# A change to a kernel

A Trainium2 kernel in Tile. Each change is traced through the code before it is run; then its result is given, and at the end why.

## The inputs

From the reference program:

~~~python
kernel_name = 'mk_adj_resnorm_d2_adj_64_d89787'
def setup_inputs(seed: int = 0):
    np.random.seed(seed)
    _w = jnp.asarray
    def _rec_inputs():
        import jax
        import jax.numpy as jnp
        _gk = jax.random.key(seed)
        x = -0.0002928 + 1 * jax.random.normal(jax.random.fold_in(_gk, 1), (8, 2048, 64), jnp.float32)
        _a = jax.random.bernoulli(jax.random.fold_in(_gk, 2), 0.00195312, (2048, 2048))
        _a = jnp.logical_or(_a, jnp.swapaxes(_a, -1, -2))
        _a = jnp.logical_or(_a, jnp.eye(2048, dtype=bool))
        _af = _a.astype(jnp.float32)
        _af = _af / jnp.maximum(_af.sum(-1, keepdims=True), 1.0)
        adj = _af
        return x, adj
    x, adj = _rec_inputs()
    def _L0_gnn_setup():
        import jax, jax.numpy as jnp
        import numpy as np
        key = jax.random.key(seed)
        ks = jax.random.split(key, 5)
        B, N, IN, OUT, K, D = (32, 2048, 64, 64, 3, 16)
        x = jax.random.normal(ks[0], (B, N, IN), dtype=jnp.float32)
        A = jax.random.uniform(ks[1], (N, N), dtype=jnp.float32)
        A = A / jnp.sum(A, axis=-1, keepdims=True)
        embedding = jax.random.normal(ks[2], (N, D), dtype=jnp.float32) * 0.3
        weight = jax.random.normal(ks[3], (D, K, IN, OUT), dtype=jnp.float32) * 0.1
        bias = jax.random.normal(ks[4], (D, OUT), dtype=jnp.float32) * 0.1
        return {'x': x, 'A': A, 'embedding': embedding, 'weight': weight, 'bias': bias}
    _L0_gnn_all = _L0_gnn_setup()
    _L0_gnn_in = {k: v for k, v in _L0_gnn_all.items() if k in ('embedding', 'weight', 'bias', )}
    del _L0_gnn_all
    def _L1_gnn_setup():
        import jax, jax.numpy as jnp
        import numpy as np
        B, N, IN_SIZE, K, OUT = (32, 2048, 64, 2, 64)
        NUM_MATRICES = 2 * K + 1
        key = jax.random.key(seed)
        k1, k2, k3, k4 = jax.random.split(key, 4)
        inputs_and_state = jax.random.normal(k1, (B, N, IN_SIZE), dtype=jnp.float32)
        support0 = jax.random.uniform(k2, (N, N), dtype=jnp.float32) / N
        support1 = jax.random.uniform(k3, (N, N), dtype=jnp.float32) / N
        fan_in, fan_out = (IN_SIZE * NUM_MATRICES, OUT)
        std = 1.414 * np.sqrt(2.0 / (fan_in + fan_out))
        weight = jax.random.normal(k4, (fan_in, fan_out), dtype=jnp.float32) * std
        bias = jnp.zeros((OUT,), dtype=jnp.float32)
        return {'inputs_and_state': inputs_and_state, 'support0': support0, 'support1': support1, 'weight': weight, 'bias': bias}
    _L1_gnn_all = _L1_gnn_setup()
    _L1_gnn_in = {k: v for k, v in _L1_gnn_all.items() if k in ('weight', 'bias', )}
    del _L1_gnn_all
    return {
        "x": x,
        "adj": adj,
        "L0_gnn_embedding": _L0_gnn_in["embedding"],
        "L0_gnn_weight": _L0_gnn_in["weight"],
        "L0_gnn_bias": _L0_gnn_in["bias"],
        "L1_gnn_weight": _L1_gnn_in["weight"],
        "L1_gnn_bias": _L1_gnn_in["bias"],
    }
~~~

## The kernel

This version passes the check below. Parts that the changes do not touch are left out, as marked.

~~~python
from contextlib import ExitStack
from itertools import chain
import concourse.bass as bass
import concourse.tile as tile
from concourse import mybir
from concourse.masks import make_identity
from concourse._compat import with_exitstack
F32 = mybir.dt.float32
F32R = mybir.dt.float32r
BF16 = mybir.dt.bfloat16
I32 = mybir.dt.int32
AF = mybir.ActivationFunctionType
ALU = mybir.AluOpType
AX = mybir.AxisListType
PSUM = bass.MemoryType.PSUM
P = 128
B, N, C = 8, 2048, 64
NT = N // P
D = 16
DG = 4
EPS = 1e-5
FIRST = 8
HL = 8
RAW = 5
WARM = 12
SLOTS = 3
SPLIT = 4096.0
def rows(adj, t):
    h, j = divmod(t, NT // 2)
    return adj[h, :, :, j * P : (j + 1) * P].rearrange("k m n -> m k n")
@with_exitstack
def pattern(
# ... lines 33 to 35 left out
    xT: bass.AP,
    adj: bass.AP,
    diag: bass.AP,
    rcols: bass.AP,
# ... lines 40 to 44 left out
):
    nc = tc.nc
    def pool(stack, name, bufs, **kw):
        return stack.enter_context(tc.tile_pool(name=name, bufs=bufs, **kw))
# ... lines 49 to 62 left out
    def bank(name):
        return psum.tile([P, 2, 512], F32, tag="ps", name=name)
    z0 = [z0pool.tile([P, B * C], F32, tag=f"z0_{k}", name=f"z0_{k}") for k in range(NT)]
    z1 = keep.tile([P, NT, B * C], F32, tag="z1", name="z1")
    z2 = keep.tile([P, NT, B * C], F32, tag="z2", name="z2")
    z = [z0, [z1[:, t, :] for t in range(NT)], [z2[:, t, :] for t in range(NT)]]
    def bc(s, t):
        return z[s][t].rearrange("p (b c) -> p b c", c=C)
    rcol = keep.tile([P, NT], F32, tag="rcol", name="rcol")
    equal = keep.tile([P, 5 * NT], F32, tag="equal", name="equal")
    nonzero = keep.tile([P, 2 * NT], F32, tag="nonzero", name="nonzero")
    eps = keep.tile([P, 1], F32, tag="eps", name="eps")
    root = work.tile([P, B], F32, tag="ln_s", name="root")[:, :1]
    part = keep.tile([P, B], F32, tag="part", name="part")
    rrow = rowpool.tile([P, N], F32, tag="rrow", name="rrow")
    ident = keep.tile([P, P], F32, tag="ident", name="ident")
    pack_sb = const.tile([P, NT * D], F32, tag="pack", name="pack_sb")
    emb_sb = pack_sb[:, : NT * D].rearrange("p (t d) -> p t d", d=D)
    bias1 = keep.tile([P, C], F32, tag="bias1", name="bias1")
    ebias = const.tile([P, NT, C], F32, tag="ebias", name="ebias")
    w_high, w_low, w_mixed = w_parts = [
        [const.tile([P, D, C], F32R, tag=f"{part}{k}", name=f"{part}{k}") for k in range(3)] for part in ("wh", "wl", "wm")
    ]
    v = keep.tile([P, 3, C], F32, tag="v", name="v")
    def load(q, to, src):
        return tc.keep_in_program_order(q.dma_start(out=to, in_=src))
    in_order = []
    def ordered(ins):
        if in_order:
            tc.keep_in_program_order(ins)
    def first_constants():
        load(nc.scalar, z[0][0], x[0].rearrange("n b c -> n (b c)"))
        load(nc.scalar, rcol, rcols)
        nc.vector.memset(eps, EPS)
        tc.keep_in_program_order(nc.scalar.activation(root, eps, AF.Sqrt))
        idle = spool.tile([P, 5 * P], BF16, tag="s", name="idle")
        nc.vector.memset(idle, 0.0)
        first = bank("first")
        for _ in range(WARM):
            nc.tensor.matmul(first[:, 0, :], lhsT=idle[:, :P], rhs=idle[:, P:], start=True, stop=True)
        nc.vector.memset(part, 1.0 / C)
        make_identity(nc, ident)
    def node_bias(pb):
        eT, b0_sb = bias_sb[:, : N // 4], bias_sb[:, N // 4 :]
        for j in range(4):
            for g in range(4):
                q = slice(32 * g, 32 * g + D)
                nc.tensor.matmul(
                    pb[g // 2][:, g % 2, j * C : (j + 1) * C], lhsT=eT[q, j * P : (j + 1) * P], rhs=b0_sb[q],
                    start=True, stop=True, tile_position=(32 * g, 0),
                )
    def keep_node_bias(pb, h):
        to = ebias[:, 8 * h : 8 * h + 8, :].rearrange("p (g t) c -> p g (t c)", g=2)
        ordered(nc.vector.tensor_copy(to, pb[h][:, :, : 4 * C]))
    wl = work2.tile([P, 5, C], F32, tag="t0", name="wl")
    bias_sb = work2.tile([P, N // 4 + C], F32, tag="t0", name="bias_sb")
    loads = [(bias_sb, bias), (pack_sb, pack[:, : NT * D]), (wl.rearrange("p k o -> p (k o)"), pack[:, NT * D + C :])]
    loads += [(bias1, pack[:, NT * D : NT * D + C]), (rrow, diag.to_broadcast([P, N]))]
    def weights():
        vec = nc.vector
        w24 = const.tile([P, C], F32, tag="w24", name="w24")
# ... lines 124 to 130 left out
        mean = const.tile([P, 4], F32, tag="mean", name="mean")
# ... lines 132 to 137 left out
    def load_weights(*ks):
        for k in ks:
            w[k] = rawp.tile([P, D, C], F32, tag="raw", name="w")
            load(nc.sync, w[k].rearrange("p d o -> p (d o)"), w0[k])
    def weight_parts():
        vec = nc.vector
        yield vec.tensor_sub(w[0], w[0], w[2])
        yield vec.tensor_scalar_mul(w[2], w[2], 2.0)
        for k in (0, 2, 1):
            yield nc.scalar.copy(w_high[k], w[k])
            yield vec.tensor_tensor(w_low[k], w[k], w_high[k], ALU.subtract)
            yield vec.scalar_tensor_tensor(w[k], w_low[k], SPLIT, w_high[k], ALU.mult, ALU.add)
            yield vec.tensor_scalar_mul(w_mixed[k], w[k], SPLIT / (SPLIT - 1.0))
            yield vec.tensor_scalar_mul(w_low[k], w_low[k], -SPLIT)
        yield vec.tensor_scalar_mul(emb_sb, emb_sb, 1.0 - 1.0 / SPLIT)
    def load_slab(src, shape):
        raw = rawp.tile(shape, F32, tag="raw", name="raw")
        load(nc.sync, raw, src)
        return raw
    def slab(k, n0, width):
        h, j = divmod(n0, N // 2)
        return load_slab(adj[h, k, :, j : j + width], [P, width])
    def places(raw):
        s = spool.tile(list(raw.shape), F32R, tag="s", name="s")
        ordered(nc.vector.tensor_scalar(s, raw, 0.0, None, ALU.not_equal))
        return s
    def places_equal(raw, n0, count):
        s = spool.tile(list(raw.shape), F32R, tag="s", name="s")
        r = rrow[:, n0 : n0 + raw.shape[1]]
        ordered(nc.vector.scalar_tensor_tensor(s, raw, 0.0, r, ALU.add, ALU.is_equal, accum_out=count))
        return s
    def high(src, to):
        ordered(nc.scalar.copy(to[0], src))
    def low(src, to):
        ordered(nc.vector.tensor_tensor(to[1], src, to[0], ALU.subtract))
    def halves(src, to=None):
        if to is None:
            to = [hpool.tile([P, B * C], F32R, tag="hl", name="hl") for _ in range(2)]
        high(src, to)
        low(src, to)
        return to
    def add_block(accs, s, hl, first, last):
        order = [(i, h) for i in range(len(accs)) for h in range(2)]
        if first:
            order.sort(key=lambda ih: ih[1])
        for i, h in order:
            nc.tensor.matmul(
                accs[i], lhsT=s[:, i * P : (i + 1) * P], rhs=hl[h],
                start=(first and h == 0), stop=(last and h == 1),
            )
    todo = []
    def nothing():
        pass
    def run(steps, begun={}):
        got = [begun.get(i, {}) for i in range(len(steps))]
        for i in range(-6, len(steps)):
            for ahead in range(6, -1, -1):
                for lead, part in steps[i + ahead] if 0 <= i + ahead < len(steps) else ():
                    if lead == ahead:
                        part(got[i + ahead])
            for _ in range(2):
                if todo and i >= 0:
                    todo.pop(0)()
    def banks(n):
        pairs = [bank("acc") for _ in range(n // 2)]
        return [p[:, i] for p in pairs for i in range(2)]
    def evict(to, t, a, on_act):
        r = rcol[:, t : t + 1]
        if on_act:
            got = xcpool.tile(list(a.shape), F32, tag="ln_xc", name="got")
            ordered(nc.scalar.activation(got, a, AF.Copy, scale=r))
            ordered(nc.gpsimd.tensor_tensor(to, to, got, ALU.add))
        else:
            ordered(nc.vector.scalar_tensor_tensor(to, a, r, to, ALU.mult, ALU.add))
    def by_half(tt):
        return tt.rearrange("p j (h n) -> p h j n", h=2)
    def transposed(src, pt=None):
        pt = bank("pt") if pt is None else pt
        for j in range(B // 2):
            for h in range(2):
                q = slice(h * C, (h + 1) * C)
                nc.tensor.transpose(pt[:, h, j * C : (j + 1) * C], src[q, 2 * j * C : 2 * (j + 1) * C], ident[q, q])
        return pt[:, :, : B // 2 * C].rearrange("p h (j n) -> p h j n", n=C)
    def transpose(src, tag, pt=None):
        tt = xcpool.tile([P, B // 2, P], F32, tag="ln_xc", name=tag)
        ordered(nc.scalar.copy(by_half(tt), transposed(src, pt)))
        return tt
    def parts(src, to, view, quick=False):
        high, low, mixed = to
        ordered(nc.scalar.copy(view(high), src))
        yield
        ordered(nc.vector.tensor_tensor(view(low), src, view(high), ALU.subtract))
        yield
        if quick:
            ordered(nc.vector.scalar_tensor_tensor(mixed, high, 1.0 / SPLIT, low, ALU.mult, ALU.add))
        else:
            ordered(nc.scalar.activation(mixed, high, AF.Copy, scale=1.0 / SPLIT))
            ordered(nc.gpsimd.tensor_tensor(mixed, mixed, low, ALU.add))
        yield
    def wide(c):
        return c.unsqueeze(2).to_broadcast([P, B, C])
    def rsqrt_parts(ss):
        def col(name):
            m = max(B, ss.shape[1])
            return (work if m == B else keep).tile(list(ss.shape), F32, tag=f"{name}{m}", name=name)
# ... lines 243 to 255 left out
    def rsqrt(ss):
        return [*rsqrt_parts(ss)][-1]
    def squares(src):
        sq = work.tile(list(src.shape), F32, tag="ln_sq", name="sq")
        ordered(nc.scalar.activation(sq, src, AF.Square))
        return sq
    def square_sums(src, to):
        ordered(nc.vector.tensor_reduce(to, squares(src), AX.X, ALU.add))
    def layernorm(src):
        s = work.tile([P, B], F32, tag="ln_s", name="s")
        ordered(nc.vector.tensor_reduce(s, src, AX.X, ALU.add))
        ordered(nc.vector.tensor_tensor(s, s, part, ALU.mult))
        xc = xcpool.tile([P, B, C], F32, tag="ln_xc", name="xc")
# ... lines 269 to 272 left out
        ss = work.tile([P, B], F32, tag="ln_ss", name="ss")
        ordered(nc.vector.tensor_reduce(ss, sq, AX.X, ALU.add))
        sd, r0, va, q, r = [work.tile([P, B], F32, tag=f"{name}{B}", name=name) for name in ("ln_sd", "ln_r0", "ln_v", "ln_q", "ln_r")]
# ... lines 276 to 285 left out
    def store(t, r):
        got = xcpool.tile([P, B, C], F32, tag="ln_xc", name="got")
        nc.gpsimd.tensor_tensor(got, bc(2, t), wide(r), ALU.mult)
        nc.scalar.dma_start(out=out[t], in_=got)
    def begin_sum(t):
        acc = work.tile([P, B, C], F32, tag="acc", name="acc")
        for g in range(2):
            ordered(nc.gpsimd.tensor_tensor(
                acc[:, 4 * g : 4 * g + 4, :].rearrange("p (j i) c -> p j i c", j=2),
                bc(0, t)[:, 4 * g : 4 * g + 4, :].rearrange("p (i j) c -> p j i c", j=2),
                ebias[:, t : t + 1, :].unsqueeze(1).to_broadcast([P, 2, 2, C]), ALU.add,
            ))
        return acc
    def mix0(t, tt, acc, at, pieces):
        def block(pm, lhsT, ds):
            for k in range(3):
                for n in range(3):
                    for j in range(2):
                        q = slice(j * C, (j + 1) * C)
                        nc.tensor.matmul(
                            pm[:, j], lhsT=tt[k][n][q, lhsT, :], rhs=w_parts[n][k][q, ds, :],
                            start=(k == 0 and n == 0), stop=(k == 2 and n == 2),
                        )
        def e(d):
            return emb_sb[:, t, d : d + 1]
        def by_batch(g, i):
            pm = bank("pm").rearrange("p j (d c) -> p j d c", c=C)
            block(pm, 2 * g + i, slice(0, 2 * DG))
            if i == 0:
                aside[g] = [rawp.tile([P, DG, 2, 2, C], F32, tag="raw", name="aside") for _ in range(2)]
            for d in range(2 * DG):
                ordered(nc.scalar.activation(aside[g][d // DG][:, d % DG, :, i, :], pm[:, :, d, :], AF.Copy, scale=e(d)))
        def by_four(g, dg):
            dg -= 2
            pm = bank("pm").rearrange("p j (i d c) -> p j i d c", i=2, d=DG)
            for i in range(2):
                block(pm[:, :, i], 2 * g + i, slice(dg * DG, (dg + 1) * DG))
            for d in range(DG):
                part = acc[:, 4 * g : 4 * g + 4, :]
                got = pm[:, :, :, d, :].rearrange("p j i c -> p (j i) c")
                ordered(nc.vector.scalar_tensor_tensor(part, got, e(dg * DG + d), part, ALU.mult, ALU.add))
        aside = {}
        def add_aside(g):
            one, other = [a.rearrange("p d j i c -> p d (j i) c") for a in aside[g]]
            part = acc[:, 4 * g : 4 * g + 4, :]
            for to, more in ((one, other), (one[:, :2], one[:, 2:]), (one[:, 0], one[:, 1]), (part, one[:, 0])):
                ordered(nc.gpsimd.tensor_tensor(to, to, more, ALU.add))
        for n, (g, i) in enumerate(pieces):
            for work_here in at[n]:
                if isinstance(work_here, int):
                    add_aside(work_here)
                else:
                    work_here()
            (by_batch if i < 2 else by_four)(g, i)
        return layernorm(acc)
    def project(t, hT, pus=None):
        for g in range(2):
            pm = bank("pu") if pus is None else pus[g]
            for i in range(2):
                for j in range(2):
                    q = slice(j * C, (j + 1) * C)
                    nc.tensor.matmul(
                        pm[:, j, i * 3 * C : (i + 1) * 3 * C], lhsT=hT[q, 2 * g + i, :], rhs=v[q],
                        start=True, stop=True,
                    )
            got = pm[:, :, : 6 * C].rearrange("p j (i k c) -> p j i k c", i=2, k=3)
            order = ["p (i j) c -> p j i c", "p (j i) c -> p j i c", "p (j i) c -> p j i c"]
            to = [bc(k, t)[:, 4 * g : 4 * g + 4, :].rearrange(order[k], j=2) for k in range(3)]
            for k in range(3):
                ordered(nc.scalar.copy(to[k], got[:, :, :, 2 - k, :]))
    def add_bias(t):
        to = bc(2, t)
        ordered(nc.vector.tensor_tensor(to, to, bias1.unsqueeze(1).to_broadcast([P, B, C]), ALU.add))
    HALF = N // 2
    Q = N // 4
    BC = B * C // 2
    KK = NT // 2
    first_constants()
    sums_of = scratch.tile([KK, 2, P, 4, Q], BF16, tag="sums", name="sums_of")
    S1, S2, S4, S3 = range(4)
    quarters = scratch.tile([KK, P, 2, 2, Q], BF16, tag="quarters", name="quarters")
    corner = scratch.tile([KK, P, 2, Q], BF16, tag="corner", name="corner")
    couple, stores = [], []
    def put_together(g, kk, x0, x1):
        to = z2[:, 2 * (kk % 8) : 2 * (kk % 8) + 2, :].rearrange("p t n -> p (t n)").bitcast(BF16)
        to = to.rearrange("p (i n) -> p i n", i=4)
        for i, (a, b, op) in enumerate((
            (x0[:, 1], x1[:, 1], ALU.add), (to[:, S1], x0[:, 0], ALU.subtract),
            (x1[:, 0], to[:, S2], ALU.subtract), (x0[:, 0], x0[:, 1], ALU.subtract),
        )):
            ordered(nc.vector.tensor_tensor(to[:, i], a, b, op))
        stores.append(lambda: ordered(nc.scalar.dma_start(out=sums_of[kk, g], in_=to)))
        if len(stores) > 1:
            stores.pop(0)()
    def hop_x(g, kk, j):
        k = kk + KK * j
        def features(got):
            if g == 0 and k == 0:
                got["raws"] = [load_slab(adj[h, 0, :, :Q], [P, Q]) for h in range(2)]
        def operands(got):
            if g == 0 and k == 0:
                s = got["s"] = spool.tile([P, 2, Q], F32R, tag="s", name="s")
                hl = got["hl"] = [hpool.tile([P, B * C], F32R, tag="hl", name="hl") for _ in range(2)]
                high(z[0][0], hl)
                for h in range(2):
                    ordered(nc.vector.tensor_scalar(s[:, h], got["raws"][h], 0.0, None, ALU.not_equal))
                    if h == 0:
                        low(z[0][0], hl)
            else:
                if g == 0:
                    load(nc.sync, z[0][k], x[k].rearrange("n b c -> n (b c)"))
                raw = load_slab(adj[:, k, :, g * Q : (g + 1) * Q].rearrange("h m n -> m h n"), [P, 2, Q])
                got["s"] = places(raw)
                got["hl"] = halves(z[0][k])
                if g == 1 and len(loads) > 4:
                    load(nc.sync, *loads.pop(0))
            couple.append(got["s"])
            if j == 1:
                put_together(g, kk, *couple)
                couple.clear()
        def out(i):
            t = 4 * g + i if i < 4 else 4 * g + i + 4
            a, r = accs[i], rcol[:, t : t + 1]
            if i % 2:
                ordered(nc.vector.tensor_scalar_mul(z[1][t], a, r))
            else:
                ordered(nc.scalar.activation(z[1][t], a, AF.Copy, scale=r))
        def use(got):
            s, hl = got["s"], got["hl"]
            if kk == 0 and j == 0:
                accs[:] = banks(8)
            last = kk == KK - 1 and j == 1
            add_block(accs, s.rearrange("p h n -> p (h n)"), hl, kk == 0 and j == 0, last)
            if last:
                for i in range(8 if g == 0 else 4):
                    out(i)
            seen = xcpool.tile([P, 2, Q], BF16, tag="ln_xc", name="seen")
            i = g * NT + k
            ordered(nc.scalar.activation(seen, s, AF.Copy, accum_out=nonzero[:, i : i + 1]))
            if j == 1:
                ordered(nc.scalar.dma_start(out=quarters[kk, :, :, g, :], in_=seen))
            else:
                ordered(nc.scalar.dma_start(out=corner[kk, :, g, :], in_=seen[:, 0]))
            if last and g == 1:
                stores.pop(0)()
                todo.extend(lambda i=i: out(i) for i in range(4, 8))
        return [(4, features), (2, operands), (0, use)]
    M1, M6, M7, M5, M3, M2, M4 = PRODUCTS = (
        ((0, 0), "B11", None), (S2, "T2", None), (S3, "T3", None), (S1, "T1", (1, 1)),
        (S4, "B22", (0, 1)), ((0, 1), "B21", (0, 0)), ((1, 1), "T4", (1, 0)),
    )
    def seven_products(s, to, sums, more, wait=4, raw=()):
        kept = {}
        def sum_of_y(kk, name):
            def quarter(half, b):
                return z[s][kk + KK * (half - 1)][:, (b - 1) * BC : b * BC]
            def add(to, a, b, op):
                ordered(nc.vector.tensor_tensor(to, a, b, op))
                return to
            if name[0] == "B":
                return quarter(int(name[1]), int(name[2]))
            if name == "T2":
                if kk % 2 == 0:
                    tag = "acc" if kk < KK // 2 else "ln_sq"
                    kept[kk // 2] = work.tile([P, 2, BC], F32, tag=tag, name="t2")
                y = kept[kk // 2][:, kk % 2]
                return add(y, add(y, quarter(2, 2), quarter(1, 2), ALU.subtract), quarter(1, 1), ALU.add)
            if name == "T4":
                y = kept[kk // 2][:, kk % 2]
                return add(y, y, quarter(2, 1), ALU.subtract)
            y = xcpool.tile([P, BC], F32, tag="ln_xc", name="y")
            a, b = (quarter(1, 2), quarter(1, 1)) if name == "T1" else (quarter(2, 2), quarter(1, 2))
            return add(y, a, b, ALU.subtract)
        def step(p, kk):
            which, name, finished = PRODUCTS[p]
            def sum_y(got):
                got["y"] = sum_of_y(kk, name)
            def y_high(got):
                hl = hpool.tile([P, 2, BC], F32R, tag="hl", name="hl")
                got["hl"] = [hl[:, 0], hl[:, 1]]
                if name == "T4":
                    got["y"] = kept[kk // 2][:, kk % 2]
                elif name[0] == "B":
                    sum_y(got)
                high(got["y"], got["hl"])
            def y_low(got):
                low(got["y"], got["hl"])
            def load_sum(got):
                if which in raw:
                    return
                got["raw"] = rawp.tile([P, 2, Q], BF16, tag="raw", name="raw")
                if which == (0, 0):
                    load(nc.sync, got["raw"], corner[kk])
                elif isinstance(which, tuple):
                    load(nc.sync, got["raw"], quarters[kk, :, which[0]])
                else:
                    load(nc.sync, got["raw"], sums_of[kk, :, :, which, :].rearrange("g m n -> m g n"))
            def operands(got):
                if which in raw:
                    got["s"] = places(slab(kk, 0, HALF))
                else:
                    s = spool.tile([P, 2, Q], F32R, tag="s", name="s")
                    ordered(nc.scalar.copy(s, got["raw"]))
                    got["s"] = s.rearrange("p g n -> p (g n)")
                if loads:
                    load(nc.sync, *loads.pop(0))
            def use(got):
                if p == 0 and kk == 0:
                    sums.extend([bank("accT") for _ in range(2)] for _ in range(2))
                acc, hl, S = sums[p % 2], got["hl"], got["s"]
                for i in range(2):
                    for h in range(2):
                        for c in range(2):
                            nc.tensor.matmul(
                                acc[i][:, c], lhsT=hl[h][:, i * P : (i + 1) * P], rhs=S[:, c * 512 : (c + 1) * 512],
                                start=(kk == 0 and h == 0), stop=(kk == KK - 1 and h == 1),
                            )
                if p == 3:
                    sum_of_y(kk, "T4")
                for f in more.get((p, kk), ()):
                    f()
                if kk < KK - 1:
                    return
                if p < 6:
                    todo.extend([nothing] * wait)
                for i in range(2):
                    for c in range(2):
                        todo.append(lambda i=i, c=c: put(acc[i][:, c], i, c))
                while p == 6 and todo:
                    todo.pop(0)()
                todo.extend(more.get(p, ()))
            def put(src, i, c):
                src = src.rearrange("p (t n) -> p t n", n=P)
                def add(where, first, op=ALU.add):
                    ordered(nc.vector.tensor_tensor(to(*where, i, c), to(*first, i, c), src, op))
# ... lines 521 to 533 left out
            return before + [(4, y_high), (3, y_low), (4, load_sum), (3 if which in raw else 2, operands), (0, use)]
        return [step(p, kk) for p in range(7) for kk in range(KK)]
    def to_z2(a, b, i, c):
        return z2[:, 8 * a + 4 * c : 8 * a + 4 * c + 4, (2 * b + i) * P : (2 * b + i + 1) * P]
    def times_r(t):
        to = z2[:, t, :].rearrange("p (j n) -> p j n", n=P)
        r = rrow[:, t * P : (t + 1) * P].unsqueeze(1).to_broadcast([P, B // 2, P])
        ordered(nc.gpsimd.tensor_tensor(to, to, r, ALU.mult))
    accs = []
    in_order.append(True)
    pieces = chain(weights(), weight_parts())
    sums2 = []
    def by_pair(a):
        return a.rearrange("p (j n) -> p j n", n=P)
    def operands(t, quick=False):
        xt = work2.tile([P, B // 2, P], F32, tag="t0", name="xt")
        load(nc.sync, xt, xT[t])
        tt = [None] * 3
        def begin(k, src):
            where, tag = ((rawp, "raw"), (spool, "s"))[k != 2]
            high = hpool.tile([P, B // 2, P], F32R, tag="hl", name="hl")
            pair = where.tile([P, 2, B // 2, P], F32R, tag=tag, name="parts")
            tt[k] = [high, pair[:, 0], pair[:, 1]]
            return parts(src, tt[k], by_half if k == 1 else lambda to: to, quick)
        def of_x():
            yield from begin(0, xt)
        def of_hop(pt=None):
            yield from begin(1, transposed(z[1][t], pt))
        def of_second():
            yield from begin(2, by_pair(z[2][t]))
        return tt, of_x(), of_hop, of_second()
    first_tile = []
    def begin_first():
        first_tile.extend(operands(0, True))
    def all_of(steps):
        for _ in steps:
            pass
    def piece():
        ordered(next(pieces))
    more = {
        (0, 3): [
            lambda: node_bias(sums2[1]),
            lambda: todo.extend(lambda h=h: keep_node_bias(sums2[1], h) for h in range(2)),
        ],
        1: [piece] * 11,
        (2, 0): [lambda: load_weights(0, 2)],
        (3, 0): [lambda: load_weights(1)],
        2: [piece] * 8,
        3: [piece] * 8,
        4: [piece] * 2,
        (4, 4): [begin_first],
        (5, 4): [lambda: all_of(first_tile[1])],
        (6, 4): [lambda: times_r(0), lambda: first_tile.append(first_tile[2](sums2[1][1]))],
        (6, 5): [lambda: next(first_tile[4])],
        (6, 6): [lambda: all_of(first_tile[3]), lambda: times_r(1)],
        (6, 7): [lambda: all_of(first_tile[4]), lambda: first_tile.append(begin_sum(0))],
    }
    second = seven_products(1, to_z2, sums2, more, raw=((0, 0),))
    run([hop_x(g, kk, j) for g in range(2) for kk in range(KK) for j in range(2)] + second)
    while todo:
        todo.pop(0)()
    for _ in range(2):
        bank("skip")
    zT, tpool = {}, ExitStack()
    last_h = {}
    sums3 = []
    def last_transposed():
        last_h["T"] = transpose(h, "hT", sums3[1][0])
    def last_projected():
        project(NT - 1, last_h["T"], (sums3[1][1], sums3[1][0]))
        layer0.close()
        t_pool = pool(tpool, "fzT", 1, reuse_waits="tile")
        for a in range(2):
            for c in range(2):
                zT[a, c] = t_pool.tile([P, 4, B * C], F32, tag=f"zT{a}{c}", name="zT")
    def to_zT(a, b, i, c):
        return zT[a, c][:, :, (2 * b + i) * P : (2 * b + i + 1) * P]
    def back(ts, pairs, b):
        to = [pairs[n // 4][:, :, n % 4 * P : (n % 4 + 1) * P] for n in range(len(ts))]
        for t, a in zip(ts, to):
            for i in range(2):
                block = slice((2 * b + i) * P, (2 * b + i + 1) * P)
                for j in range(2):
                    q = slice(j * C, (j + 1) * C)
                    nc.tensor.transpose(
                        a[:, j, i * C : (i + 1) * C], zT[t // 8, t // 4 % 2][q, t % 4, block], ident[q, q]
                    )
        return to
    def add_back(t, a, b):
        to = z[1][t][:, b * BC : (b + 1) * BC].rearrange("p (j n) -> p j n", j=2)
        ordered(nc.vector.scalar_tensor_tensor(to, a, rcol[:, t : t + 1], to, ALU.mult, ALU.add))
    def quarter_back(a, b, which):
        ts, got = range(8 * a, 8 * a + 8), []
        def two(n):
            for m in (n, n + 1):
                add_back(ts[m], got[m], b)
        work_here = [nothing, nothing, lambda: got.extend(back(ts, sums3[which], b)), nothing]
        return work_here + [lambda n=n: two(n) for n in range(0, 8, 2)]
    third = seven_products(0, to_zT, sums3, {
        (0, 5): [last_transposed],
        (0, 6): [last_projected],
        **{(2 + t // KK, t % KK): [lambda t=t: add_bias(t)] for t in range(NT)},
        3: quarter_back(1, 1, 1), 4: quarter_back(0, 1, 0), 5: quarter_back(0, 0, 1),
    }, wait=2)
    third_got = {}
    def early(i, *kinds):
        got = third_got.setdefault(i, {})
        for lead, part in sorted(third[i], key=lambda part: -part[0]):
            if part.__name__ in kinds:
                part(got)
        third[i] = [part for part in third[i] if part[1].__name__ not in kinds]
    def go(it):
        return lambda: next(it)
    y, s = ("y_high", "y_low"), ("load_sum", "operands")
    acc, h, norm = first_tile[5], None, None
    tt = first_tile[0]
    coming = operands(1)
    for t in range(NT):
        got, last = {}, t == NT - 1
        at = [[] for _ in range(8)]
        n1, n2, n3 = [lambda: next(norm)] * 3 if t else [nothing] * 3
        if not last:
            following, of_x, of_hop, of_second = coming
            of_hop = of_hop()
            at[1] += [go(of_x)] * (1 if t else 3)
            at[2] += [go(of_hop), n1, go(of_hop), go(of_hop), n2]
            if t + 2 < NT:
                at[2] += [lambda: times_r(t + 2)]
                at[4] += [lambda: got.update(coming=operands(t + 2))]
            at[3] += [n3, go(of_second), lambda: got.update(acc=begin_sum(t + 1))]
            at[4] += [go(of_second), go(of_second)]
            at[6] += [0]
            at[7] += [lambda: got.update(hT=transpose(h, "hT"))] if t else []
            pieces = [(0, 0), (0, 4), (0, 5), (1, 2), (0, 1), (1, 3), (1, 4), (1, 5)]
        else:
            at[1] += [n1, lambda: early(0, *y, *s)]
            at[2] += [n2, n3, lambda: early(1, *y, *s)]
            at[3] += [0, lambda: early(2, *y)]
            at[4] += [lambda: early(3, *y)]
            at[5] += [lambda: early(4, *y), lambda: got.update(hT=transpose(h, "hT"))]
            at[6] += [lambda: project(t - 1, got["hT"])]
            at[7] += [1]
            pieces = [(0, 0), (0, 1), (0, 4), (1, 0), (1, 1), (0, 5), (1, 4), (1, 5)]
        norm_now = mix0(t, tt, acc, at, pieces)
        if 0 < t < NT - 1:
            project(t - 1, got["hT"])
        if "coming" in got:
            coming = got["coming"]
            next(coming[1])
            next(coming[1])
        norm = norm_now
        h = next(norm)
        if not last:
            tt, acc = following, got["acc"]
    todo.extend([nothing] * 4 + [lambda: next(norm)] * 3)
    def count(name, src):
        c = work.tile([P, 1], F32, tag=name, name=name)
        tc.keep_in_program_order(nc.vector.tensor_reduce(c, src, AX.X, ALU.add))
        return c
    def check():
        zeros = work.tile([P, NT], F32, tag="zeros", name="zeros")
        tc.keep_in_program_order(nc.vector.tensor_scalar(zeros, rcol, 0.0, None, ALU.is_equal))
        bad = work.tile([P, 1], F32, tag="bad", name="bad")
        tc.keep_in_program_order(nc.vector.tensor_tensor(bad, count("n_nz", nonzero), count("n_eq", equal[:, : NT + 2 * (NT - G)]), ALU.not_equal))
        tc.keep_in_program_order(nc.vector.tensor_add(bad, bad, count("n_0", zeros)))
        ones = work.tile([P, 1], F32, tag="ones", name="ones")
        tc.keep_in_program_order(nc.vector.memset(ones, 1.0))
        return bad, ones
    def make_flag(bad, ones):
        pf = bank("pf")
        nc.tensor.matmul(pf[0:1, 0, 0:1], lhsT=bad, rhs=ones, start=True, stop=True)
        tc.keep_in_program_order(nc.vector.tensor_scalar(flag, pf[0:1, 0, 0:1], 0.0, None, ALU.is_gt))
    def load_flag():
        loaded, (odd,) = nc.values_load_multi_w_load_instructions(flag[0:1, 0:1], min_val=0, max_val=1)
        for load in loaded:
            behind.enter_context(tc.issue_after(load.ins))
        return odd
    G = 6
    late = []
    hls = {}
    sums = keep.tile([P, G, B], F32, tag="sums", name="sums")
    late_values = {}
    waiting = []
    def hop_g(k):
        def operands(got):
            if k == 0:
                hops.close()
            if k == 8:
                tpool.close()
            if k in (0, 8):
                side = dict(side="right") if k == 0 else {}
                late.append(pool(ctx, f"flate{k}", 1, reuse_waits="tile", **side))
            got["s"] = places_equal(slab(k, 0, G * P), 0, equal[:, k : k + 1])
            hl = late[-1].tile([P, 2, B * C], F32R, tag=f"hl{k}", name="hl")
            hls[k] = halves(z[1][k], [hl[:, 0], hl[:, 1]])
        def use(got):
            s, hl, end = got["s"], hls[k], k == NT - 1
            if k == 0:
                pairs = [*sums3[1], sums3[0][0]]
                accs[:] = [p[:, i] for p in pairs for i in range(2)]
            add_block(accs[:4], s, hl, k == 0, end)
            waiting.append((s[:, 4 * P :], hl, k == 0, end))
            if k > 0:
                while waiting:
                    add_block(accs[4:], *waiting.pop(0))
            if k in (1, 3):
                ts = range(8, 12) if k == 1 else range(12, NT)
                for t, a in zip(ts, back(ts, [sums3[0][1]], 0)):
                    add_back(t, a, 0)
            if end:
# ... lines 744 to 747 left out
    def hop_tile(t, c):
        def operands(got):
            in_order.clear()
            raw = rawp.tile([P, 8, P], F32, tag="raw", name="raw")
            tc.keep_in_program_order(nc.sync.dma_start(out=raw, in_=rows(adj, t)[:, 8 * c : 8 * c + 8, :]))
            s = got["s"] = spool.tile([P, 8, P], F32R, tag="s", name="s")
            i = NT + 2 * (t - G) + c
            nc.vector.scalar_tensor_tensor(
                s, raw, 0.0, rrow[:, t * P : (t + 1) * P].unsqueeze(1).to_broadcast([P, 8, P]),
                ALU.add, ALU.is_equal, accum_out=equal[:, i : i + 1],
            )
        def last_half(a, h):
            bs = slice(4 * h, 4 * h + 4)
            evict(z[2][t][:, h * BC : (h + 1) * BC], t, a, False)
            ss = work.tile([P, B // 2], F32, tag="ln_ss", name="ss")
            src = bc(2, t)[:, bs]
            squared = work.tile(list(src.shape), F32, tag="ln_sq", name="sq")
# ... lines 765 to 771 left out
            to = xcpool.tile([P, B // 2, C], F32, tag="ln_xc", name="got")
            nc.vector.tensor_tensor(to, src, scale, ALU.mult)
            nc.sync.dma_start(out=out[t][:, bs], in_=to)
        def last_tile(s):
            late_values[c] = s
            if c == 0:
                late_values["acc"] = bank("a")
            for h, d in ((0, c),) if c == 0 else ((0, 1), (1, 0), (1, 1)):
                if h == 1 and d == 0:
                    late_values["acc"] = bank("a")
                a = late_values["acc"][:, 0, :BC]
                for i in range(8):
                    k = 8 * d + i
                    hl = [y[:, h * BC : (h + 1) * BC] for y in hls[k]]
                    add_block([a], late_values[d][:, i, :], hl, k == 0, k == NT - 1)
                if d == 1:
                    if h == 1:
                        late_values["odd"] = load_flag()
                    last_half(a, h)
        def use(got):
# ... lines 792 to 816 left out
            ss = work.tile([P, B], F32, tag="ln_ss", name="ss")
# ... lines 818 to 825 left out
def general(
    ctx: ExitStack,
    tc: tile.TileContext,
    x: bass.AP,
    adj: bass.AP,
    bias: bass.AP,
    pack: bass.AP,
    w0: bass.AP,
    out: bass.AP,
):
    nc = tc.nc
    const = ctx.enter_context(tc.tile_pool(name="const", bufs=1))
    zpool = ctx.enter_context(tc.tile_pool(name="z", bufs=1))
    work = ctx.enter_context(tc.tile_pool(name="work", bufs=2))
    apool = ctx.enter_context(tc.tile_pool(name="adj", bufs=SLOTS))
    ps_hop = ctx.enter_context(tc.tile_pool(name="ps_hop", bufs=2, space=PSUM))
    ps_tp = ctx.enter_context(tc.tile_pool(name="ps_tp", bufs=2, space=PSUM))
    ps_mix = ctx.enter_context(tc.tile_pool(name="ps_mix", bufs=2, space=PSUM))
    z = [zpool.tile([P, 2, B, C], F32, tag=f"z{t}", name=f"z{t}") for t in range(NT)]
    ident = const.tile([P, P], F32, tag="ident", name="ident")
    make_identity(nc, ident)
    emb_sb = const.tile([P, NT, D], F32, tag="emb", name="emb_sb")
    ebias = const.tile([P, NT, C], F32, tag="ebias", name="ebias")
    w = [const.tile([P, D, C], F32, tag=f"w{k}", name=f"w{k}") for k in range(3)]
    v = const.tile([P, 3, C], F32, tag="v", name="v")
    bias1 = const.tile([P, C], F32, tag="bias1", name="bias1")
    def load_constants():
        nc.scalar.dma_start(out=emb_sb, in_=pack[:, : NT * D].rearrange("p (t d) -> p t d", d=D))
        b0_sb = work.tile([D, C], F32, tag="ln_xc", name="b0_sb")
        nc.scalar.dma_start(out=b0_sb, in_=bias[0:D, N // 4 :])
        for g in range(4):
            eT = work.tile([D, N // 4], F32, tag="acc", name=f"eT{g}")
            nc.scalar.dma_start(out=eT, in_=bias[32 * g : 32 * g + D, : N // 4])
            pb = ps_tp.tile([P, 4, C], F32, tag="tp", name=f"pb{g}")
# ... lines 860 to 864 left out
        wl = work.tile([P, 5, C], F32, tag="ln_sq", name="wl")
# ... lines 866 to 868 left out
        w24 = work.tile([P, C], F32, tag="x2", name="w24")
# ... lines 870 to 878 left out
    def load_block(t, tag):
        a = apool.tile([P, NT, P], F32, tag="a", name=f"a{t}_{tag}")
        nc.sync.dma_start(out=a, in_=rows(adj, t))
        blocks[t] = a
    def prefetch(o, i, tag):
        if i + SLOTS < NT:
            load_block(o[i + SLOTS], tag)
    def next_order(o):
        return o[NT - SLOTS :] + o[: NT - SLOTS]
    def hop(t, src, ks):
        ph = ps_hop.tile([P, B, C], F32, tag="hop", name="ph")
        for j, k in enumerate(ks):
            nc.tensor.matmul(ph, lhsT=blocks[t][:, k, :], rhs=src(k), start=(j == 0), stop=(j == NT - 1))
        return ph
    def first_sums(slabs):
        accs = [ps_hop.tile([P, B, C], F32, tag="hop", name="ph") for _ in range(2)]
        accs += [ps_tp.tile([P, B, C], F32, tag="tp", name="pt") for _ in range(2)]
        for _ in range(2):
            pm = ps_mix.tile([P, 2, B, C], F32, tag="mix", name="pm")
# ... lines 898 to 905 left out
    def transpose(src, tag):
        tt = work.tile([P, B // 2, P], F32, tag=tag, name=tag)
        pt = ps_tp.tile([P, B // 2, P], F32, tag="tp", name="pt")
        for j in range(B // 2):
            nc.tensor.transpose(pt[:, j, :], src[:, 2 * j : 2 * j + 2, :], ident)
        nc.scalar.copy(tt, pt)
        return tt
    def layernorm(src):
        def col(name):
            return work.tile([P, B], F32, tag=name, name=name)
        def wide(c):
            return c.unsqueeze(2).to_broadcast([P, B, C])
# ... lines 918 to 921 left out
        xc = work.tile([P, B, C], F32, tag="ln_xc", name="xc")
        nc.gpsimd.tensor_tensor(xc, src, wide(nm), ALU.add)
        sq = work.tile([P, B, C], F32, tag="ln_sq", name="sq")
# ... lines 925 to 941 left out
    def mix0(t, tt):
        acc = work.tile([P, B, C], F32, tag="acc", name="acc")
        for g in range(2):
            part = acc[:, 4 * g : 4 * g + 4, :]
            nc.gpsimd.tensor_tensor(
                part.rearrange("p (j i) c -> p j i c", j=2),
                z[t][:, 0, 4 * g : 4 * g + 4, :].rearrange("p (i j) c -> p j i c", j=2),
                ebias[:, t : t + 1, :].unsqueeze(1).to_broadcast([P, 2, 2, C]), ALU.add,
            )
            for dg in range(D // DG):
                ds = slice(dg * DG, (dg + 1) * DG)
                pm = ps_mix.tile([P, 2, 2, DG, C], F32, tag="mix", name="pm")
                for i in range(2):
                    for k in range(3):
                        for j in range(2):
                            q = slice(j * C, (j + 1) * C)
                            nc.tensor.matmul(
                                pm[:, j, i], lhsT=tt[k][q, 2 * g + i, :], rhs=w[k][q, ds, :],
                                start=(k == 0), stop=(k == 2),
                            )
                for d in range(DG):
                    dd = dg * DG + d
                    nc.vector.scalar_tensor_tensor(
                        part, pm[:, :, :, d, :].rearrange("p j i c -> p (j i) c"), emb_sb[:, t, dd : dd + 1], part, ALU.mult, ALU.add
                    )
        return layernorm(acc)
    def project(t, h, u):
        hT = transpose(h, "hT")
        for g in range(2):
            pm = ps_mix.tile([P, 2, 512], F32, tag="mix", name="pu")
            for i in range(2):
                for j in range(2):
                    q = slice(j * C, (j + 1) * C)
                    nc.tensor.matmul(
                        pm[:, j, i * 3 * C : (i + 1) * 3 * C], lhsT=hT[q, 2 * g + i, :], rhs=v[q],
                        start=True, stop=True,
                    )
            got = pm[:, :, : 6 * C].rearrange("p j (i k c) -> p j i k c", i=2, k=3)
            bs = slice(4 * g, 4 * g + 4)
            for k in range(2):
                nc.scalar.copy(u[t][:, k, bs, :].rearrange("p (j i) c -> p j i c", j=2), got[:, :, :, 2 - k, :])
            nc.vector.tensor_tensor(
                z[t][:, 0, bs, :].rearrange("p (j i) c -> p j i c", j=2), got[:, :, :, 0, :],
                bias1.unsqueeze(1).unsqueeze(1).to_broadcast([P, 2, 2, C]), ALU.add,
            )
    ks = list(range(NT))
    with tc.tile_pool(name="slab", bufs=1) as spool:
        slabs = []
        for k in range(NT):
            nc.scalar.dma_start(out=z[k][:, 0], in_=x[k])
            slabs.append(spool.tile([P, FIRST, P], F32, tag=f"s{k}", name=f"s{k}"))
            nc.sync.dma_start(out=slabs[k], in_=adj[0, k].rearrange("m (t n) -> m t n", n=P))
        for i in range(SLOTS):
            load_block(FIRST + i, 0)
        load_constants()
        first_sums(slabs)
    upool = ctx.enter_context(tc.tile_pool(name="u", bufs=1))
    u = [upool.tile([P, 2, B, C], F32, tag=f"u{t}", name=f"u{t}") for t in range(NT)]
# ... lines 1000 to 1008 left out
    for i, t in enumerate(order):
# ... lines 1010 to 1013 left out
        x2 = work.tile([P, B, C], F32, tag="x2", name="x2")
        nc.vector.scalar_tensor_tensor(x2, ph, 2.0, z[t][:, 0], ALU.mult, ALU.subtract)
        prefetch(order, i, 1)
        if mixed is not None:
            project(*mixed, u)
        if behind is not None:
            mixed = bt, mix0(bt, tt)
        behind = (t, x2)
    bt, x2 = behind
    tt = [transpose(z[bt][:, 0], "t0"), transpose(z[bt][:, 1], "t1"), transpose(x2, "t2")]
    project(*mixed, u)
    project(bt, mix0(bt, tt), u)
    ks = order
    order = next_order(order)
# ... lines 1028 to 1033 left out
    for i, t in enumerate(order):
        ph = hop(t, lambda k: z[k][:, 1], ks)
        acc = work.tile([P, B, C], F32, tag="acc", name="acc")
# ... lines 1037 to 1039 left out
def gnn_kernel(tc, x, xT, adj, diag, rcols, bias, pack, w0, out):
    nc = tc.nc
    with tc.tile_pool(name="flag", bufs=1) as fpool:
        flag = fpool.tile([1, 1], I32, tag="flag", name="flag")
        odd = pattern(tc, x, xT, adj, diag, rcols, bias, pack, w0, out, flag)
        with tc.If(odd > 0):
            general(tc, x, adj, bias, pack, w0, out)
def kernel(x, adj, L0_gnn_embedding, L0_gnn_weight, L0_gnn_bias, L1_gnn_weight, L1_gnn_bias):
    import numpy as _np
    import concourse.bacc as _bacc
    from concourse.bass_utils import run_bass_kernel_spmd as _run
    def lay(a):
        return _np.ascontiguousarray(a)
    def spread(a):
        to = _np.zeros((4, 32, a.shape[2]), a.dtype)
        to[:, :D] = a.transpose(1, 0, 2)
        return to.reshape(P, -1)
    def twice(a):
        return _np.concatenate([a, a], axis=0)
    x, adj, emb = _np.asarray(x), _np.asarray(adj), _np.asarray(L0_gnn_embedding)
    arrays = {
        "in_x": lay(x.reshape(B, NT, P, C).transpose(1, 2, 0, 3)),
        "in_xT": lay(x.reshape(B // 2, 2, NT, P, C).transpose(2, 1, 4, 0, 3).reshape(NT, P, B // 2, P)),
        "in_adj": lay(adj.T.reshape(NT, P, 2, N // 2).transpose(2, 0, 1, 3)),
        "in_diag": lay(_np.diagonal(adj).reshape(1, N)),
        "in_rcols": lay(_np.diagonal(adj).reshape(NT, P).T),
        "in_bias": _np.concatenate([
            spread(emb.T.reshape(D, 4, N // 4)),
# ... lines 1068 to 1079 left out
    args = [nc.dram_tensor(k, a.shape, mybir.dt.from_np(a.dtype), kind="ExternalInput").ap() for k, a in arrays.items()]
    args.append(nc.dram_tensor("out_0", (NT, P, B, C), F32, kind="ExternalOutput").ap())
# ... lines 1082 to 1084 left out
    got = r.results[0]["out_0"]
    return lay(got.transpose(2, 0, 1, 3).reshape(B, N, C))
~~~

## The check

Each version is built for the chip and then run in the instruction-level simulator with its race detector on. The run must end, and the outputs must be finite and agree with the reference within bounds. A version can fail by a data race, a semaphore race, a deadlock, NaN or inf, wrong values, a read of memory that it has not written, or a refusal by the build. The simulator fills memory that was never written with NaN and refuses most reads of bytes that still belong to an earlier tile. Tile gives a tile its slot at its first write; tiles of one tag take their slots in the order in which the code first writes them, while other ready work may be reordered; a deadlock over slots is found when the kernel is built. The race detector takes semaphore waits and drains, with what follows from them, as order. Queue order serves between TensorE's matmuls and transposes, except in the row-tile case below; on another engine it does not order a compute instruction's write after an earlier compute instruction's read, whatever the distance. It also counts as data races, when nothing orders them, two engines on one PSUM bank and 32-partition quadrant, reads included; two matmuls from different row tiles of one tiling mode into one bank and quadrant; and two Pool instructions in which different Q7 cores both read or both write the same 16 partitions, the cores being counted from each operand's start partition. A wait on an engine's compute instruction covers its earlier compute instructions. Most reads of SBUF or PSUM bytes last written under another tensor's name are refused, padding included.

## Change 1, to the kernel above

~~~diff
--- before.py
+++ after.py
@@ -365,7 +365,7 @@
     S1, S2, S4, S3 = range(4)
     quarters = scratch.tile([KK, P, 2, 2, Q], BF16, tag="quarters", name="quarters")
     corner = scratch.tile([KK, P, 2, Q], BF16, tag="corner", name="corner")
-    couple, stores = [], []
+    couple, due, stores = [], [], []
     def put_together(g, kk, x0, x1):
         to = z2[:, 2 * (kk % 8) : 2 * (kk % 8) + 2, :].rearrange("p t n -> p (t n)").bitcast(BF16)
         to = to.rearrange("p (i n) -> p i n", i=4)
@@ -380,17 +380,21 @@
     def hop_x(g, kk, j):
         k = kk + KK * j
         def features(got):
-            if g == 0 and k == 0:
-                got["raws"] = [load_slab(adj[h, 0, :, :Q], [P, Q]) for h in range(2)]
+            if g == 0 and kk == 0:
+                got["raws"] = [load_slab(adj[h, k, :, :Q], [P, Q]) for h in range(2)]
+                if j == 1:
+                    load(nc.sync, z[0][k], x[k].rearrange("n b c -> n (b c)"))
         def operands(got):
-            if g == 0 and k == 0:
+            if g == 0 and kk == 0:
                 s = got["s"] = spool.tile([P, 2, Q], F32R, tag="s", name="s")
                 hl = got["hl"] = [hpool.tile([P, B * C], F32R, tag="hl", name="hl") for _ in range(2)]
-                high(z[0][0], hl)
+                high(z[0][k], hl)
+                if j == 1:
+                    low(z[0][k], hl)
                 for h in range(2):
                     ordered(nc.vector.tensor_scalar(s[:, h], got["raws"][h], 0.0, None, ALU.not_equal))
-                    if h == 0:
-                        low(z[0][0], hl)
+                    if h == 0 and j == 0:
+                        low(z[0][k], hl)
             else:
                 if g == 0:
                     load(nc.sync, z[0][k], x[k].rearrange("n b c -> n (b c)"))
@@ -399,10 +403,14 @@
                 got["hl"] = halves(z[0][k])
                 if g == 1 and len(loads) > 4:
                     load(nc.sync, *loads.pop(0))
+            while due:
+                due.pop(0)()
             couple.append(got["s"])
             if j == 1:
-                put_together(g, kk, *couple)
+                due.append(lambda both=couple[:]: put_together(g, kk, *both))
                 couple.clear()
+                if g == 1 and kk == KK - 1:
+                    due.pop(0)()
         def out(i):
             t = 4 * g + i if i < 4 else 4 * g + i + 4
             a, r = accs[i], rcol[:, t : t + 1]
@@ -597,10 +605,12 @@
     zT, tpool = {}, ExitStack()
     last_h = {}
     sums3 = []
-    def last_transposed():
-        last_h["T"] = transpose(h, "hT", sums3[1][0])
-    def last_projected():
-        project(NT - 1, last_h["T"], (sums3[1][1], sums3[1][0]))
+    def last_transposed(t):
+        last_h["T"] = transpose(last_h[t], "hT", sums3[1][0])
+    def last_projected(t):
+        project(t, last_h["T"], (sums3[1][1], sums3[1][0]))
+        if t < NT - 1:
+            return
         layer0.close()
         t_pool = pool(tpool, "fzT", 1, reuse_waits="tile")
         for a in range(2):
@@ -630,8 +640,10 @@
         work_here = [nothing, nothing, lambda: got.extend(back(ts, sums3[which], b)), nothing]
         return work_here + [lambda n=n: two(n) for n in range(0, 8, 2)]
     third = seven_products(0, to_zT, sums3, {
-        (0, 5): [last_transposed],
-        (0, 6): [last_projected],
+        (0, 1): [lambda: last_transposed(NT - 2)],
+        (0, 2): [lambda: last_projected(NT - 2)],
+        (0, 6): [lambda: last_transposed(NT - 1)],
+        (0, 7): [lambda: last_projected(NT - 1)],
         **{(2 + t // KK, t % KK): [lambda t=t: add_bias(t)] for t in range(NT)},
         3: quarter_back(1, 1, 1), 4: quarter_back(0, 1, 0), 5: quarter_back(0, 0, 1),
     }, wait=2)
@@ -670,8 +682,7 @@
             at[2] += [n2, n3, lambda: early(1, *y, *s)]
             at[3] += [0, lambda: early(2, *y)]
             at[4] += [lambda: early(3, *y)]
-            at[5] += [lambda: early(4, *y), lambda: got.update(hT=transpose(h, "hT"))]
-            at[6] += [lambda: project(t - 1, got["hT"])]
+            at[5] += [lambda: early(4, *y)]
             at[7] += [1]
             pieces = [(0, 0), (0, 1), (0, 4), (1, 0), (1, 1), (0, 5), (1, 4), (1, 5)]
         norm_now = mix0(t, tt, acc, at, pieces)
@@ -682,7 +693,7 @@
             next(coming[1])
             next(coming[1])
         norm = norm_now
-        h = next(norm)
+        last_h[t] = h = next(norm)
         if not last:
             tt, acc = following, got["acc"]
     todo.extend([nothing] * 4 + [lambda: next(norm)] * 3)
~~~

### Trace

1. Hunks in order.
 - A list `due` is added.
 - `features` now covers k=0 and k=8 of g=0: two [P, Q] "raw" tiles each. For j=1 it also loads `z[0][8]` on the sync queue.
 - `operands` builds `s` and `hl` for both; for j=1 `low` comes before the two compares.
 - `put_together` (reads two "s" tiles, writes z2) is deferred through `due`.
 - `last_transposed(t)` and `last_projected(t)` take a tile: 14 at (0,1) and (0,2), 15 at (0,6) and (0,7). They use PSUM tiles `sums3[1][0]` and `sums3[1][1]`.
 - The last tile's hooks lose the transpose and projection of tile 14.
 - `last_h[t]` keeps each h.

2. Does `z[0][8]` have one writer before its first read? Step index is 16g+2kk+j, so k=8 is index 1. `features` has lead 4 and runs at i=-3; `operands` has lead 2 and runs at i=-1. The load stands in `features`, `high(z[0][k], hl)` follows, and Tile adds the wait. The else branch, which would load it again, is not taken for g=0, kk=0. At g=1 the test `g == 0 and kk == 0` is false, so k=0 and k=8 take the ordinary path without reloading x. One writer, ahead of its readers.

3. Shapes at index 1: `adj[h, k, :, :Q]` gives [128, 512] and goes to `s[:, h]`, also [128, 512]. Both h are written, which equals what `places` made from the [P, 2, Q] slab. `hl[0]` is written by `high` before `low` reads it.

4. Could the raw tiles block? Indices 0 and 1 ask for four. The pool's line is left out, so its count is not printed. If a fourth had to wait, it would wait for the index-0 compare on VectorE, which needs only raws 0 and 1 and `z[0][0]`, loaded on the scalar queue. None of these stands behind the waiting sync load, so no cycle forms.

5. Does deferral hold "s" slots too long? Index 2 operands (i=0) write s2, and only then does `while due` emit `put_together(0, 0, s0, s1)`. With two slots, s2's VectorE write would wait for a later VectorE read: a deadlock. The spool line is left out, so the count must come from other printed code. In `operands(t)`, k=0 and k=1 put `pair` in spool. In the mix loop, `following`'s second pair is written at `at[2]`, while `tt`'s two pairs are read by later pieces and `following` already holds its first: four live. With three, the ordered VectorE write would stand ahead of the `by_four` evictions that PE needs to finish reading `tt`, so the passing kernel needs at least four. Three suffice here: s3 is written at i=1, after use of index 0 and `put_together` were both emitted at i=0. In a middle trip, index 2m+2 is written at i=2m; s(2m-1) had its sums at index 2m operands (i=2m-2) and its use at i=2m-1. The slots suffice.

6. The ends of the `due` chain. g=0, kk=7 is queued at index 15 and emitted at index 16, with g and kk captured by that `hop_x` call and `both` bound as a default copied before `couple.clear()`. Pair (1,6), queued at index 29, drains at index 30. At index 31 pair (1,7) is appended and popped at once, which also pops the store of (1,6). `stores` then holds one entry, and `stores.pop(0)()` in use of index 31 (i=31) finds it. The first `load_sum` of `sums_of` belongs to p=1, index 40, at i=36, after that store in program order.

7. z2 staging: chunk kk is rewritten at g=1. The store of (0,7) is emitted by `put_together(1,0)`, well before (1,7) rewrites chunk 7. Earlier chunks have the same spacing, and Tile sees the DMA read of z2.

8. Is h of tile 14 complete and still alive at (0,1)? Its three remaining norm steps run at t=15 in `at[1]` and `at[2]`. The "ln_xc" writes are then h14, h15, hT14, hT15. `sum_y` tiles for T1 and T3 need two slots at least, because y of a later index is written by VectorE before `y_low` of the previous one reads. With two: h15 takes the second; hT14's copy follows the transposes that are h14's last readers, so that slot frees. hT15 can likewise take h15's slot, or hT14's after projection. Parts of `layernorm` are left out and cannot be read for further allocations.

9. Tile 15: `todo` holds four `nothing` and three norm steps, two popped per i. They run at i=2 and i=3, before (0,6).

10. PSUM. `sums3` is filled at use of index 0; p=0 accumulates only in `sums3[0]`, and `sums3[1]` starts at index 8. Transpose 14 at i=1, projection at i=2, transpose 15 at i=6 and projection at i=7 all fall inside this gap. Reuse of `sums3[1][0]` waits for the ScalarE copies under Tile's tracking. In `transposed` the row tile is h and the bank is `pt[:, h]`; in `project` both go by j. So row tiles stay in separate banks. The p=1 matmul with `start` at kk=0, h=0 overwrites after the copies.

11. Do the later projections overtake readers? `project` writes z0, z1 and z2 of tiles 14 and 15. p=0 reads z0[0..7] only. T2 of kk=6 and 7 (indices 14 and 15) reads z0[14] and z0[15]; `run` caps leads at 6, so at i=8 and i=9 earliest, after i=2 and i=7. The `sum_y` lead is in a left-out line, but the cap closes this. `add_bias(14)` and `add_bias(15)` come at (3,6) and (3,7).

12. `layer0.close()` and the zT tiles now come at (0,7). In `use`, the `more` functions run before the `put` lambdas for p=0 are appended, and `to_zT` looks up `zT` at call time, so the dictionary is filled. The `t < NT - 1` return prevents an early close at tile 14. `got["hT"]` is read only for 0<t<15, where `at[7]` still fills it.

13. The riskiest new access is the deferred read of two "s" tiles after a third is written. It is closed by the four live pairs in the mix loop. Next is the projection of tile 15 at (0,7), one step before `sums3[1]` starts; Tile's waits order it. No fault was found on printed lines, so the forecast is a pass, with pool sizes in left-out lines as the residual risk.

Verdict before the run: it passes the check (chance of passing: 90 in 100).

### Result

The version passed the check.

## Why change 1 passed

A near version deadlocked:

~~~text
DeadlockException: Deadlock detected!
Tile raw_837 (needed by I-838, InstDMACopy from kernel.py::88) is waiting for a slot of tag 'raw' (without tag= or offset=, a tile's tag is its name) of pool 'fraw' (bufs=5); all of that tag's slots are held by raw_678, raw_719, raw_746, raw_778, raw_805.
Tile s_680 (needed by I-681, InstTensorScalarPtr from kernel.py::162) is waiting for a slot of tag 's' (without tag= or offset=, a tile's tag is its name) of pool 'fs' (bufs=4); all of that tag's slots are held by s_557, s_590, s_617, s_645.
If the tiles on a line above must be live at the same time, raise bufs= for their tag or give some of them another tag.
[cut]
~~~

From that version to this one:

~~~diff
--- before.py
+++ after.py
@@ -404,5 +404,5 @@
                 if g == 1 and len(loads) > 4:
                     load(nc.sync, *loads.pop(0))
-            while due and kk > 0:
+            while due:
                 due.pop(0)()
             couple.append(got["s"])
~~~

The weak place is the deferred read of two "s" tiles. `places` writes the new "s" tile in VectorE program order before the drain, so each deferred `put_together` must be emitted before the write that reuses its operands' slots. `while due:` runs at every index.

With bufs=4, s16 and s17 take the slots of s12 and s13, whose sums were emitted at index 14. s18 takes the slot of s14, whose sums are emitted at index 16.

The near version had `while due and kk > 0:`. At g=0 the extra test costs nothing, because `due` is empty at indices 0 and 1. At g=1 it skips indices 16 and 17, so `put_together(0, 7, ...)` is first emitted at index 18, after s18's compare. That compare needs s14's slot, while s14's last reader stands behind it on VectorE.

The message agrees: `s_680`, an InstTensorScalarPtr as in `places`, waits with all four "s" slots held, likely s14 to s17. The waiting `raw_837`, with all five "raw" slots held, is likely the loads backing up behind that compare. The message shows the exhausted slots; the order comes from the code.

On a chip. No chip run of this version is shown, and a pass in the simulator leaves that open.

The trace in hindsight. The forecast was right. Steps 5 and 6 decided it: step 5 named the hazard, a later "s" write ahead of the deferred read, and step 6 put the (0,7) sums at "index 16", the drain that the near version skips. Step 5 inferred "at least four" slots from the mix loop; the message prints bufs=4 for "s". Step 4's doubt about four raw tiles closes with bufs=5. Step 8 rested partly on the left-out lines of `layernorm` and on an inferred two "ln_xc" slots. The pass settles, for the build and the simulator, the new times of the last two transposes and projections.

To carry over. When a read of pooled tiles is deferred through a list, check at every boundary of the outer loop that the drain is emitted, on the in-order engine, before the write that reuses those tiles' slots; a guard on the inner index can skip a drain on the second outer trip.
